# A change to a kernel

A Trainium2 kernel in Tile. Each change is traced through the code before it is run; then its result is given, and at the end why.

## The kernel

This version passes the check below. Parts that the changes do not touch are left out, as marked.

~~~python
from bisect import bisect_right
from contextlib import ExitStack
import concourse.bass as bass
import concourse.tile as tile
from concourse import mybir
from concourse._compat import with_exitstack
from concourse.masks import make_identity
F32 = mybir.dt.float32
F32R = mybir.dt.float32r
F16 = mybir.dt.float16
BF = mybir.dt.bfloat16
I32 = mybir.dt.int32
# ... lines 13 to 18 left out
P = 128
# ... lines 20 to 27 left out
class Counted:
    def __init__(self, engine):
        self.engine, self.cycles, self.done = engine, 0, []
    def add(self, i, to, moving):
# ... lines 32 to 39 left out
        self.done.append((self.cycles, i.ins.name))
# ... lines 41 to 50 left out
SL = 17
CAP = SL * P
SLF = 13
FRONT = 256
BACK = CAP + P + 256
REGIONS = ((0, 3), (19, 3), (41, 3), (64, 3), (82, 2), (96, 3))
REGION = tuple(k for k, (_, n) in enumerate(REGIONS) for _ in range(n))
NARROW = ((0,), (0, 1), (0, 1), (1, 2), (1, 2), (2,), (2, 3), (3,), (3, 4), (3, 4), (4, 5), (4, 5), (5, 6), (5, 6),
          (6, 7), (6, 7), (7,))
WHOLE = 2
CUT = 8
STEPS2 = {"first": (9.3, 9.35, 9.4, 11.3, 11.35, 17.4),
          "second": (16.35, 17.5, 17.55, 18.8, 18.85, 25.9),
          "f": (-4, 5),
          "marks": 3,
          "h": (25.95, 25.96, 26.2, 28.2, 28.25, 29, 29.01, 33.4, 34.56),
          "d": ((34.6, 35.6, 12), (35.82, 36.7, 12), (42.91, 43.3, 30), (43.4, 45.2, 11), (45.32, 45.95, 7)),
          "second0": (12.3, 12.35, 12.4, 12.5, 12.6, 12.65),
          "sums0": (12.45, 12.55),
          "busy": ((0.3, 40), (9.02, 12)),
          "copy": 0.1,
          "tail": 0.1,
          "move": (3.3, 3.6, 12.4),
          "warm": (9, 6),
          "w2": 17.05}
LAST2 = {1: {"d": ((34.6, 35.6, 12), (35.82, 36.7, 10), (42.91, 45, 42), (46, 46.9, 8))},
         0: {"h": (25.95, 25.96, 27.02, 27.1, 27.2, 28.5, 28.51, 28.55, 28.56),
             "d": ((30.1, 43.1, 72),)}}
FIRST2 = {0: {"h": (28.36, 28.37, 28.45, 28.6, 28.65, 34.41, 34.42, 34.48, 34.56)}}
STEPS3 = {"f": -13,
          "marks": -5,
          "q": (-19, -17.27, -3.5, -2),
          "s": (1.9, 2.2, 2.35, 2.4, 5.6, 5.7, 9.5),
          "round": 0.9,
          "r": (16.7, 16.7, 16.72, 16.75, 19.25, 19.3, 16.71, 16.73, 20.5, 20.6),
          "t": (16.74, 16.78, 16.79),
          "d": ((19.5, 22.5, 7), (22.8, 26.2, 5)),
          "y": (26.6, 26.7, 26.8, 29.5, 29.6),
          "x": 30}
LAST3 = {1: {"r": (16.7, 16.7, 16.72, 16.75, 16.76, 16.83, 16.71, 16.73, 20.3, 20.5),
             "d": ((19.5, 22.5, 6), (33.5, 33.8, 6)),
             "y0": 26.6, "y": (34.4, 34.41, 34.42, 34.43, 34.44)},
         0: {"s": (-0.31, -0.27, -0.22, -0.15, 3.4, 3.45, 9.5),
             "r": (16.9, 16.9, 16.92, 16.99, 17.38, 17.39, 16.91, 16.93, 17.425, 17.427),
             "t": (16.97, 17.1, 17.11),
             "d": ((19.5, 22.5, 6), (22.8, 26.2, 6)),
             "y0": 24.9, "y": (26.6, 26.7, 26.8, 29.5, 29.6)}}
@with_exitstack
def kernel_body(
    ctx: ExitStack,
    tc: tile.TileContext,
    x: bass.AP,
    x_t: bass.AP,
    w1_t: bass.AP,
    src: bass.AP,
    dst: bass.AP,
    etype: bass.AP,
    layers,
    out: bass.AP,
):
    nc = tc.nc
    N, D = x.shape
    R = layers[0]["W"].shape[0]
    E = src.shape[0]
    NB = (N + P - 1) // P
    NP = NB * P
    DT = D // P
    HALF = D // 2
    l1, l2 = layers
    H1 = l1["H"]
    F1 = D // H1
    EP = 125
    ET = E // EP
    assert EP * ET == E and D % P == 0 and H1 == 4 and l2["H"] == 1 and R == 3
    RW = D + 4
# ... lines 126 to 132 stand in the diff
    LL = FRONT + E + BACK
    NK = (NB - 1) * SL + SLF
    V, S, G, T = nc.vector, nc.scalar, nc.gpsimd, Counted(nc.tensor)
    OOB = float(1 << 20)
    dram = ctx.enter_context(tc.tile_pool(name="fdram", bufs=1, space=DRAM))
    keep = ctx.enter_context(tc.tile_pool(name="keep", bufs=1))
    first_rows = {0: 0, 1: 1, 2: 2}
    ed_d = dram.tile([4, LL], F32, name="ed_d")
    dr_d = dram.tile([1, LL], BF, name="dr_d")
    tab1 = dram.tile([NP * R, RW], F32, name="ftab1")
    tab2 = dram.tile([NP * R, RW], F32, name="ftab2")
    xb_d = dram.tile([NP + P, D], F32, name="xb_d")
    q1_d = dram.tile([NP + P, H1 * R * 3], BF, name="q1_d")
    qv_d = [dram.tile([(e + 1) * P * R, H1], F32, name=f"qv{i}_d") for i, e in enumerate(QENDS)]
    w2_d = dram.tile([R * DT * P, 2 * D], F32, name="w2_d")
    ident = keep.tile([P, P], F32, name="fident")
    make_identity(nc, ident)
    row = keep.tile([P, P], F32, name="frow")
    G.iota(row, pattern=[[1, P]], base=0, channel_multiplier=0, allow_small_or_imprecise_dtypes=True)
    col = keep.tile([P, 1], F32, name="fcol")
    G.iota(col, pattern=[[0, 1]], base=0, channel_multiplier=1, allow_small_or_imprecise_dtypes=True)
    rel3 = keep.tile([P, R, 3], F32, name="rel3")
    for r in range(R):
        V.memset(rel3[:, r, :], float(r))
    starts = keep.tile([1, 2, 32], I32, name="starts")
    V.memset(starts, 0)
    n_all = keep.tile([P, NB + 1], F32, name="n_all")
    V.memset(n_all, 0.0)
    s_all = keep.tile([P, NB + 1], F32, name="s_all")
    V.memset(s_all, 0.0)
    cols = keep.tile([P, NB + 1], F32, name="cols")
    V.tensor_copy(cols[:, 0:1], col)
    bad = keep.tile([1, 2], F32, name="bad")
    flag = keep.tile([1, 1], I32, name="flag")
    ridx = keep.tile([P, NB, SL], I32, name="ridx")
    rfirst = keep.tile([P, len(first_rows), SL], I32, name="rfirst")
    dl = keep.tile([P, NB, SL], F32, name="fdl")
    rel = keep.tile([P, NB, SL], F32, name="rel")
    pall = keep.tile([P, NB, SL, H1], F32, name="pall")
    q2f = keep.tile([P, NB, R], F32, name="q2f")
    wkq2 = keep.tile([P, DT, 2 * R], F32, name="wkq2")
    WA, WB = 2 * RW, RW + H1 * R
    PIECES1 = [(0, i * HW, HW) for i in range(4)] + [(1, 0, HW), (1, HW, WB - HW)]
    PIECES2 = [(i * HW, min(HW, 2 * (D + R) - i * HW)) for i in range(4)]
    K2, Q2 = (0, 4, 1), (2, 3, 5)
    def split3(to, q, work, shape):
        c = work.tile(shape, F32, name="c3", bufs=2)
        V.tensor_copy(to[0], q)
        V.tensor_sub(c, q, to[0])
        V.tensor_copy(to[1], c)
        c2 = work.tile(shape, F32, name="c3", bufs=2)
        V.tensor_sub(c2, c, to[1])
        V.tensor_copy(to[2], c2)
    class Buffers:
        def __init__(self, more):
            w = [("W", i) for i in range(R * DT)]
            self.waiting = w[:4] + [("x", 0)] + w[4:DT] + [("x", 1)]
            for m in range(DT // 2, R * DT // 2):
                self.waiting += w[2 * m:2 * m + 2] + [("T", 2 * m), ("T", 2 * m + 1)]
            self.waiting.append(("x", 2))
            self.rows = [t[:, :D] for t in share] + more
            self.spare = list(range(6)) + [7] + list(range(len(share), len(self.rows)))
            self.at = {}
            self.go()
        def __getitem__(self, key):
            return self.rows[self.at[key]]
        def free(self, *key):
            self.spare.append(self.at.pop(key))
            self.go()
        def go(self):
            while self.waiting and (self.spare or self.waiting[0][0] == "x"):
                kind, i = key = self.waiting.pop(0)
                if kind == "x" and i < 2:
                    x_load(i, share[6 + 2 * i])
                    continue
# ... lines 208 to 226 left out
    def x_split(b, to):
        xt[b] = to
        raw = xs.pop(b).rearrange("p (t n) -> p t n", t=DT)
        if packed(b):
            n = P // 2
            S.copy(to[:, 0, :, :n], raw[:, :, :n])
            V.tensor_sub(to[:, 0, :, n:], raw[:, :, :n], to[:, 0, :, :n].bitcast(F32))
            return
        S.copy(to[:, 0], raw)
        V.tensor_sub(to[:, 1], raw, to[:, 0].bitcast(F32))
    def prepare(work, pools, wide, half):
        def tile_(dt):
            return work.tile([EP, ET], dt, name="e", bufs=6)
        di, si, ti = tile_(I32), tile_(I32), tile_(I32)
# ... lines 241 to 253 left out
        def store(to, t):
            G.dma_start(to[FRONT:FRONT + E].rearrange("(p t) -> p t", p=EP), t)
        dB = tile_(F32)
        V.tensor_scalar(dB, di, BIG, None, op0=ALU.mult)
        store(ed_d[1], dB)
        G.dma_start(ed_d[:, :FRONT], front)
        n = BACK // FRONT
        G.dma_start(ed_d[:, FRONT + E:].rearrange("r (c k) -> r c k", c=n),
                    pad[:, None, :].to_broadcast([4, n, FRONT]))
        G.dma_start(dr_d[:, :FRONT], padb)
        G.dma_start(dr_d[:, FRONT + E:].rearrange("r (c k) -> r c k", c=n),
# ... lines 265 to 268 left out
        V.scalar_tensor_tensor(rx, si, float(R), ti, op0=ALU.mult, op1=ALU.add)
# ... lines 270 to 273 left out
        G.dma_start(win, bass.AP(tensor=c.tensor, offset=c.offset, ap=[[ET, EP], [1, ET + P]]))
# ... lines 275 to 312 left out
    def heads(t, r):
        k, r = divmod(r, WHOLE)
        return (weights[k][s][:, t, r * RW:(r + 1) * RW].rearrange("p (h f) -> p h f", h=H1) for s in range(2))
    def weights_kq(buf, work, psum, kqr, kqs, split, piece, rows_out, more):
        V.memset(kqs, 0.0)
        V.tensor_copy(kqs[:, :, 0:8], kqr.rearrange("p t s h -> p t (s h)"))
        def warm(n):
            bank = psum.tile([P, 512], F32, name="bank", bufs=2)
            for _ in range(n):
                T.matmul(bank[:, :P], ident, ident, start=True, stop=True)
        parts = {}
        def parted(i, engine):
            r, t = divmod(i, DT)
            hi, lo = (w[:, :, :F1] for w in heads(t, r))
            own = buf["W", i].rearrange("p (h f) -> p h f", h=H1)
            S.copy(hi, own)
            engine.tensor_sub(lo, own, hi.bitcast(F32))
        def turn(m):
            r, t = divmod(2 * m, DT)
            made = parts[m] = []
            if r == 0:
                for i in range(2):
# ... lines 335 to 339 left out
                    made.append(pt)
            for i in range(2):
                if r == 0:
                    to = work.tile([P, DT // 2, 2 * P], F32, name="t", bufs=4)
                    (V.tensor_copy if i else S.copy)(
# ... lines 345 to 347 left out
                else:
                    made.append(buf["T", 2 * m + i].rearrange("p (f n) -> p f n", f=DT // 2))
            for c in range(2):
                i = 2 * m + c
                parted(i, V if (c if r < 2 else i % 3 == 2) else G)
                buf.free("W", i)
        prod = {}
        def product(m):
            r, t = divmod(2 * m, DT)
# ... lines 357 to 362 left out
            S.copy(sm, pk[:, :P])
            prod[m] = r, t, sm
        def place(r, t, sm):
# ... lines 366 to 372 left out
            k, o = divmod(r, WHOLE)
# ... lines 374 to 429 left out
    def slot(k):
        return divmod(k - SLF + SL, SL) if k >= SLF else (0, k)
# ... lines 432 to 435 left out
    def gather_rows(to, tab, b, j):
# ... lines 437 to 439 left out
        return G.indirect_dma_start(out=to, out_offset=None, in_=tab, in_offset=_index(i[:, j:j + 1]),
# ... lines 441 to 471 left out
        nc.sync.dma_start(nx, at(ed_d, 1, n * P, [[0, P], [1, 1]], r0))
        dw = work.tile([SL, P], F32, name="dw", bufs=1)
        nc.sync.dma_start(dw[:n], at(ed_d, 1, 0, [[P, n], [1, P]], r0))
        c_st[b] = nx, dw
    def a_load(pre, b):
        s = a_st[b] = {}
        r0 = start(b, regs)
        s["T"] = edge_rows[b % 2]
        nc.sync.dma_start(s["T"][:3 * SL], at(ed_d, 0, 0, [[LL, 3], [P, SL], [1, P]], r0))
    def s_load(b, parts):
        s = a_st[b]
        r0 = start(b, regs)
        s["sT"] = []
        a = 0
        for t in parts:
            n = min(t.shape[-1] // P, SL - a)
            nc.sync.dma_start(t[:, :n * P], at(dr_d, 0, a * P, [[0, P], [1, n * P]], r0))
            s["sT"] += [t[:, i * P:(i + 1) * P] for i in range(n)]
            a += n
        s["parts"] = [t[:, :t.shape[-1] // P * P] for t in parts]
    def q_at(b):
        a_st[b]["at"] = nodes(b, q1_d)
    def q_load(b, to):
        a_st[b]["q"] = to
        nc.sync.dma_start(to, a_st[b].pop("at"))
    def feature_rows(t):
        if t < H1:
            return [(0, t * F1, P)]
        o = P - (F1 - P)
        return [(0, (2 * (t - H1)) * F1 + P, F1 - P), (o, (2 * (t - H1) + 1) * F1 + P, F1 - P)]
    def second_weights(r, f, n):
        w = w2_d[r * DT * P:(r + 1) * DT * P, :].rearrange("(t p) (s f) -> p s t f", p=P, s=2)
        for s in range(2):
            nc.scalar.dma_start(weights[0][s].bitcast(F32)[:, :, r * RW + f:][:, :, :n], w[:, s, :, f:f + n])
    def second_kq(c):
        to, n = ((D, 4), (RW + D, 2))[c]
        hi, lo = (w[:, :, to:to + n] for w in weights[0])
        a = wkq2[:, :, 4 * c:4 * c + n]
        V.tensor_copy(hi, a)
        V.tensor_sub(lo, a, hi.bitcast(F32))
    def narrow(b, p):
        return b < 1 and p < 2
    def d_products(groups, due):
        turns = 0
        a = 0
        while a < len(groups):
            b, p = groups[a]
            at_ = [(p, banks[(turns + i) % len(banks)]) for i in range(2 if (b, p) == (0, 0) else 1)]
            turns += len(at_)
            a += len(at_)
            terms = ((0, 0), (0, 1)) if packed(b) else ((0, 0), (1, 0), (0, 1)) if narrow(b, p) else ((0, 0), (0, 1), (1, 0))
            at_ = [(p + i, po) for i, (p, po) in enumerate(at_)]
            for t in range(DT):
                if t in ((2, 4, 5) if len(at_) > 1 else (2,) if (b, p) == (0, 2) else (3,) if (b, p) == (1, 3) else ()):
                    yield
                for i, (s, w) in enumerate(terms):
                    for p, po in at_:
                        k, f, n = PIECES1[p]
                        to, by = po[:, :n], weights[k][w][:, t, f:f + n]
                        if narrow(b, p):
                            to = po[:, :2 * F1].rearrange("p (h f) -> p h f", h=2)
                            by = by.rearrange("p (h f) -> p h f", h=2)[:, :, :F1]
                        elif b < 1 and p == len(PIECES1) - 1:
                            to, by = po[:, :n + H1], weights[k][w][:, t, f:f + n + H1]
                        T.matmul(to, xt[b][:, s, t, :], by, start=(t == 0 and i == 0),
                                 stop=(t == DT - 1 and i == len(terms) - 1))
            due += [(b, p, po) for p, po in at_]
            yield
    asked = []
    def d_row(o, q, b, p, po):
        n = P // 2
        if narrow(b, p):
            o, po = (x.rearrange("p (h f) -> p h f", h=2) for x in (o[:, :HW], po[:, :2 * F1]))
            S.copy(o[:, :, :F1], po)
# ... lines 546 to 556 stand in the diff
            q1s = q.tile([P, H1 * R, 3], BF, name="q1s", bufs=2)
# ... lines 558 to 565 stand in the diff
                qv = q.tile([P, R, H1], F32, name="qv", bufs=2)
# ... lines 567 to 573 stand in the diff
                key = q.tile([P, H1], F32, name="key1", bufs=1)
                V.tensor_copy(key, po[:, HW + H1 * R:HW + H1 * R + H1])
                to = tab1[b * P * R:(b + 1) * P * R, :].rearrange("(p r) (h f) -> p r h f", r=R, h=H1)
                nc.sync.dma_start(to[:, 0, :, F1], key)
    def stretches(rows, at_, a, e):
        i = a
        while i < e:
            c = at_(i) % len(rows)
            k, c = rows[c]
            n = 1
            while i + n < e and rows[at_(i + n) % len(rows)][0] is k and rows[at_(i + n) % len(rows)][1] == c + n:
                n += 1
            yield i, i + n, k[:, c:c + n, :]
            i += n
    def phase1(pre, work, psum, left, due, more):
        st = a_st
        b2r = share[5][:, :D]
        nc.sync.dma_start(b2r, l2["b"][None, :].to_broadcast([P, D]))
        banks[:] = [psum.tile([P, 512], F32, name=f"po{i}", bufs=1) for i in range(2)]
        outs = [share[i][:, c * HW:(c + 1) * HW] for i in range(3) for c in range(2)]
        def a_index(b):
            s = st[b]
            t = s["pi"] = work.tile([P, 64], F32, name="pi", bufs=2)
            for i in range(2):
                for j in range(4):
                    V.transpose(t[32 * j:32 * j + 32, 32 * i:32 * i + 32],
                                s["T"][32 * i:32 * i + 32, 32 * j:32 * j + 32])
        def a_index2(b):
            pT = st[b]["pi"]
            c = SL
            V.tensor_scalar(dl[:, b, :], pT[:, c:2 * c], 1.0 / BIG, n_all[:, b:b + 1], op0=ALU.mult,
                            op1=ALU.subtract)
            inv = work.tile([P, SL], F32, name="inv", bufs=2)
            V.tensor_scalar(inv, dl[:, b, :], float(P), OOB, op0=ALU.is_ge, op1=ALU.mult)
            V.tensor_add(ridx[:, b, :], pT[:, 0:SL], inv)
            if b in first_rows:
                V.tensor_scalar(rfirst[:, first_rows[b], :], ridx[:, b, :], NP * R - 1, None, op0=ALU.min)
            V.tensor_copy(rel[:, b, :], pT[:, 2 * c:3 * c])
            if b < GQ:
                at_q = work.tile([P, SL], F32, name="at_q", bufs=1)
# ... lines 614 to 631 stand in the diff
                                     in_offset=_index(queries(b)[:, j:j + 1]), bounds_check=(QENDS[k] + 1) * P * R - 1,
                                     oob_is_err=False)
        counts = work.tile([32, 32], F32, name="counts", bufs=1)
        V.memset(counts, 0.0)
        def c_next(b):
            nx, dw = c_st.pop(b)
            k = slots(b)
            n, m = (n_all[:, b + c:b + c + 1] for c in (0, 1))
            lim = work.tile([P, 1], F32, name="lim", bufs=2)
            V.tensor_scalar(lim, n, float(P), float(N), op0=ALU.add, op1=ALU.min)
            V.tensor_scalar(m, nx, 1.0 / BIG, lim, op0=ALU.mult, op1=ALU.min)
            own = work.tile([P, 1], F32, name="own", bufs=2)
            V.tensor_scalar(own, m, BIG, None, op0=ALU.mult)
            V.tensor_scalar(dw[:k], dw[:k], own[:k], 0.0, op0=ALU.is_lt, op1=ALU.add, accum_out=counts[:k, 0:1])
            line = work.tile([32, 32], F32, name="line", bufs=1)
            V.transpose(line, counts)
            cnt = work.tile([1, 1], F32, name="cnt", bufs=2)
            V.tensor_reduce(cnt, line[0:1, :], AX.X, ALU.add)
            c, m = (slice(b + i, b + i + 1) for i in (0, 1))
            V.tensor_scalar(s_all[0:1, m], cnt, s_all[0:1, c], float(E), op0=ALU.add, op1=ALU.min)
            V.tensor_copy(starts[0:1, 0, m], s_all[0:1, m])
            V.tensor_copy(starts[0:1, 1, m], n_all[0:1, m])
            low = work.tile([P, 1], I32, name="low", bufs=2)
            V.tensor_scalar(low, n_all[:, m], col, None, op0=ALU.add)
            V.tensor_single_scalar(low, low, P - 1, op=ALU.bitwise_and)
            V.tensor_copy(cols[:, m], low)
        def a_last():
            more = work.tile([1, 1], F32, name="more", bufs=1)
            V.tensor_single_scalar(more, n_all[0:1, NB:NB + 1], float(N), op=ALU.is_lt)
            V.tensor_add(bad[:, 0:1], bad[:, 0:1], more)
        def s_load1(b):
            if b == GB:
                s_load(b, [shared[:, 7:9, :].rearrange("p n f -> p (n f)").bitcast(BF)[:, :CAP]])
            elif b == NB - 1:
                s_load(b, [work.tile([P, D], F32, name="xr", bufs=1).bitcast(BF), work.tile([P, D], BF, name="w2j", bufs=1)])
            else:
                s_load(b, [work.tile([P, CAP], BF, name="sT", bufs=2)])
        def q_load1(b):
            q_load(b, work.tile([P, H1 * R * 3], BF, name="q1", bufs=4))
        def a_q(b):
            s = st[b]
            a = 0
            for t in s["parts"]:
                n = min(t.shape[-1], CAP - a)
                V.tensor_scalar(t[:, :n], t[:, :n], cols[:, b:b + 1], None, op0=ALU.is_equal)
                a += n
        def a_oh(b):
            s = st[b]
            s["oh"] = work.tile([P, SL, R * 3], F32, name="oh", bufs=2)
            V.tensor_tensor(s["oh"], rel[:, b, :, None].to_broadcast([P, SL, R * 3]),
                            rel3.rearrange("p r s -> p (r s)")[:, None, :].to_broadcast([P, SL, R * 3]),
                            op=ALU.is_equal)
        def a_q2(b):
            s = st[b]
            pq = psum.tile([P, 2, 512], F32, name="pq", bufs=2)
            nq = H1 * R * 3
            hs = (SL + 1) // 2
            for j in range(SL):
                T.matmul(pq[:, j // hs, (j % hs) * nq:(j % hs + 1) * nq], s["sT"][j],
                         s["q"], start=True, stop=True)
            s["pq"] = pq
        def a_q3(b):
            s = st[b]
            pq = s["pq"]
            nq = H1 * R * 3
            hs = (SL + 1) // 2
            tq = work.tile([P, SL, H1, R * 3], F32, name="tq", bufs=1)
            for c in range(2):
                n = min(hs, SL - c * hs)
                V.tensor_tensor(tq[:, c * hs:c * hs + n],
                                pq[:, c, :n * nq].rearrange("p (j h k) -> p j h k", j=n, h=H1),
                                s["oh"][:, c * hs:c * hs + n, None, :].to_broadcast([P, n, H1, R * 3]), op=ALU.mult)
            V.tensor_reduce(pall[:, b], tq, AX.X, ALU.add)
        spare = {NB - 2: dict(name="kq2", bufs=1), NB - 1: dict(name="w2hl", bufs=1)}
        def d_load(b):
            n = {GB + 1: 8, GB + 2: 6}.get(b, 7 if b % 2 else None)
# ... lines 708 to 723 left out
        def w_load(i):
            if i == 0:
                for s, name in ((0, "k"), (1, "q")):
                    nc.sync.dma_start(kq2[:, s, :], l2[name].rearrange("f h -> h f").to_broadcast([P, D]))
            r, t = divmod(i, DT)
            w2[i] = share[3][:, :D]
            for p, at, n in feature_rows(t):
                nc.scalar.dma_start(w2[i][p:p + n], l2["W"][r, at:at + n, :])
        def w_split(i):
            w = w2.pop(i)
            r, t = divmod(i, DT)
            if r < WHOLE:
                hl = work.tile([P, 2, D], F32R, name="w2hl", bufs=1)
                S.copy(hl[:, 0, :], w)
                V.tensor_sub(hl[:, 1, :], w, hl[:, 0, :].bitcast(F32))
            for s in range(2):
                j = work.tile([P, D], BF, name="w2j", bufs=1)
                V.scalar_tensor_tensor(j, w, 1.0, kq2[:, s, :], op0=ALU.mult, op1=ALU.mult,
                                       accum_out=wkq2[:, t, (Q2 if s else K2)[r]:][:, 0:1])
            if r < WHOLE:
                w2[i] = hl
        def w_store(i):
            nc.sync.dma_start(w2_d[i * P:(i + 1) * P, :].rearrange("p (s f) -> p s f", s=2), w2.pop(i).bitcast(F32))
        def pad_rows():
            o = share[3]
            V.memset(o, 0.0)
            nc.sync.dma_start(q1_d[NP:, :], o[:, :H1 * R * 3 // 2].bitcast(BF))
        outs_used = []
        ev = {}
        def when(n, f, *a):
            ev.setdefault(n, []).append((f, a))
        TAIL = 6 * (GB - 1)
        S0 = 10
        when(8, pad_rows)
        when(9, G.memset, pall[:, :GQ], 0.0)
        for b in range(NB):
            c = S0 + 5 * b
            when(c - 3 if b else S0 - 1, c_load, work, b)
            when(c - 2 if b else S0 - 1, a_load, pre, b)
            when(c + 1, a_index, b)
            when(c + 2, a_index2, b)
            when(c + 1, c_next, b)
            q = max(c + 1, 6 * b + 2)
            if b < GB:
                k = (q, q, q, q + 3, q + 3, q + 4, q + 5)
            else:
                q = max(c + 2, 6 * GB + 4 + 2 * (b - GB))
                e = 6 * NB - 5 + b - GB
                k = (q, 6 * NB - 14 + b - GB, 6 * NB - 5, q + 5, e, e, e)
            for n, f in zip(k, (s_load1, q_at, q_load1, a_q, a_oh, a_q2, a_q3)):
                if b >= GQ:
                    when(n, f, b)
            if b > 1:
                t, e = {2: (2, 4), 3: (3, 10), GB: (TAIL - 8, TAIL - 3), GB + 1: (TAIL - 7, TAIL), GB + 2: (TAIL - 6, TAIL - 2), GB + 3: (TAIL - 5, TAIL - 1)}.get(
                    b, (6 * b - 11, 6 * b - 8))
                if b > 2:
                    when(t, d_load, b)
                when(e, d_split, b)
            when(9 * b // 2 + 2, p_load, b)
            when(9 * b // 2 + 5, p_plus, b)
        when(S0 + 5 * NB, a_last)
        for i in range(R * DT):
            when(6 * (2 + i), w_load, i)
            when(6 * (2 + i) + 2, w_split, i)
            if i < WHOLE * DT:
                when(6 * (2 + i) + 4, w_store, i)
        for p, (r, f, n) in enumerate(((0, 0, HW), (0, HW, D - HW), (1, 0, HW), (1, HW, D - HW))):
            when(TAIL + 4 * p + 5, second_weights, r, f, n)
        for c in range(2):
            when(TAIL + 10 + 8 * c, second_kq, c)
        for n in range(2, max(max(ev), 6 * NB) + 1):
            if n < 10:
                more(2)
            for f, a in ev.get(n, ()):
                f(*a)
            next(left, None)
# ... lines 800 to 806 stand in the diff
    def w2_load(i):
        t, p = divmod(64 * i, P)
        nc.sync.dma_start(w2_rows()[p:p + 64, t], l2["W"][WHOLE, 64 * i:64 * i + 64, :])
    def phase2(work, psum):
        bias1 = work.tile([P, F1], F32, name="fbias1", bufs=1)
        def bias_load():
            for h in range(H1):
                nc.sync.dma_start(bias1[32 * h:32 * h + 32],
                                  l1["b"][None, h * F1:(h + 1) * F1].to_broadcast([32, F1]))
        ring = [(shared, i) for i in range(9)] + [(extra, i) for i in range(NX)]
        banks[:] = [psum.tile([P, 512], F32, name=f"po{i}", bufs=1) for i in range(2)]
        rows = [work.tile([P, RW], F32, name=f"r2_{i}", bufs=1) for i in range(WHOLE)]
        tails = [work.tile([P, 4], F32, name=f"t2_{i}", bufs=1) for i in range(2)]
        for t in [t[:, D:] for t in rows] + tails:
            V.memset(t, 0.0)
            V.memset(t[:, 1:2], 1.0)
        als = [work.tile([P, SL + 2, H1], F32, name=f"al{i}", bufs=1) for i in range(2)]
        near = [work.tile([P, SL, H1], F32, name=f"near{i}", bufs=1) for i in range(2)]
        for t in als + near:
            V.memset(t, 0.0)
        st = {}
        blk = {}
        landed = {}
        def row_at(k):
            t, i = ring[k % len(ring)]
            return t[:, i, :]
        def gather(k):
            b, j = slot(k)
            i = gather_rows(row_at(k), tab1, b, j)
            paced(i, 2, b, j, -5.5)
            landed[b, j] = i.ins.name
        def part(b, u):
            return (0, CUT) if u == 0 else (CUT, slots(b))
        slot_node = work.tile([P, SL, 32], F32, name="slot_node", bufs=1)
        share_of = work.tile([P, 4, len(REGIONS)], F32, name="share_of", bufs=1)
        pairs = []
        def constants():
            low = work.tile([P, 1], I32, name="low5", bufs=1)
            V.tensor_copy(low, col)
            V.tensor_single_scalar(low, low, 31, op=ALU.bitwise_and)
            V.memset(share_of, 0.0)
            for k, (first, n) in enumerate(REGIONS):
                w, c = divmod(first, 32)
                j = REGION.index(k)
                for t, (f, e) in enumerate(((c, 32), (0, c))):
                    if f == e:
                        continue
                    V.tensor_copy(slot_node[:, j:j + n, f:e],
                                  row[:, None, 32 * (w + t) + f:32 * (w + t) + e].to_broadcast([P, n, e - f]))
                    pairs.append((w + t, k))
                    if c == 0:
                        V.memset(share_of[:, w, k:k + 1], 1.0)
                    else:
                        V.tensor_single_scalar(share_of[:, w + t, k:k + 1], low, float(c),
                                               op=ALU.is_lt if t else ALU.is_ge)
        def f_load(b, u):
            a, e = part(b, u)
            f = st["f", b, u] = exbuf.tile([H1 * (SL - CUT), W3 + 1], F32, name="f", bufs=2)
            nc.sync.dma_start(f[:H1 * (e - a)], at(ed_d, 3, a * P - REACH - 1, [[P, e - a], [0, H1], [1, W3 + 1]],
                                                   start(b, regs)))
        def alpha(b, u):
            if u == 0:
                st["a", b] = work.tile([P, SL, H1], F32, name="a", bufs=2)
            a = st["a", b]
            i, e = (0, CUT + 1) if u == 0 else (CUT + 1, slots(b))
            for i_, e_, g in stretches(ring, lambda j: base(b) + j, i, e):
                key = g.rearrange("p n (h f) -> p n h f", h=H1)[:, :, :, F1]
                V.tensor_add(a[:, i_:e_], pall[:, b, i_:e_], key)
                V.memset(key, 1.0)
            V.scalar_tensor_tensor(als[b % 2][:, 1 + i:1 + e], a[:, i:e], NEG_SLOPE, a[:, i:e], op0=ALU.mult, op1=ALU.max)
            al, to = als[b % 2], near[b % 2]
            n = max(i, 1)
            V.tensor_copy(to[:REACH, n - 1:e - 1], al[:REACH, 1 + n:1 + e])
            n = min(e, SL - 1)
# ... lines 881 to 887 left out
        def scan(b, u):
# ... lines 889 to 898 left out
            S.activation(e, e, AF.Exp)
# ... lines 900 to 914 left out
        def sums(b, u, half=None):
# ... lines 916 to 921 left out
            for j in range(n if half == 1 else a, n if half == 0 else e):
                k = REGION[j]
                c, o = divmod(k, 2)
# ... lines 925 to 932 left out
        to2, part2 = (pall[:, c * 7:(c + 1) * 7].rearrange("p b j h -> p (b j h)")[:, :NB * SL].rearrange(
# ... lines 934 to 946 left out
        def e_y(b):
            s = blk[b]
            acc = s["acc"][:, :, :HW].rearrange("p c (o f) -> p c o f", o=2)
# ... lines 950 to 968 left out
        def e_plus(b, part):
            s = blk[b]
            y, acc = s["y"], s["acc"][:, :, :HW].rearrange("p c (o f) -> p c o f", o=2)
            at_ = s["pairs"]
            for i in range(len(at_))[part]:
                w, k = at_[i]
                V.scalar_tensor_tensor(y[:, w], acc[:, k // 2, k % 2, :F1], s["zs"][:, w, k:k + 1],
                                       y[:, w] if w in [x for x, _ in at_[:i]] else bias1, op0=ALU.mult, op1=ALU.add)
            if part.stop is None:
                for w in set(range(4)) - {x for x, _ in at_}:
# ... lines 979 to 981 left out
        def e_x(b):
# ... lines 983 to 985 left out
            S.activation(s["ey"], s["y"], AF.Relu, scale=-1.0)
            S.activation(s["ey"], s["ey"], AF.Exp, scale=-1.0)
        def busy(n):
            po = banks[0]
            for _ in range(n):
                T.matmul(po[:, :P], ident, ident, start=True, stop=True)
# ... lines 992 to 1004 left out
        def high_parts(s, c):
            hT = s["hT"].rearrange("p s t (w i) -> p s t w i", i=32)
            pt = s["pt"][:, c].rearrange("p (w h i) -> p h w i", h=H1, i=32)
            if c == 0:
                S.copy(hT[:, 0, :H1], pt)
                return
            for to, rest in rests(s, 0):
                S.copy(to, rest)
        def low_parts(s, c):
# ... lines 1014 to 1018 left out
            for (to, rest), (high, _) in zip(rests(s, 1), rests(s, 0)):
# ... lines 1020 to 1044 left out
        def d_products(b):
            s = blk[b]
            hT = s["hT"]
            for p, (f, n) in enumerate(PIECES2):
                po = s["po", p] = banks[p % 2]
                i = 0
                for t in range(DT):
                    for k, w in ((0, 0), (0, 1), (1, 0)):
                        T.matmul(po[:, :n], hT[:, k, t, :], weights[0][w][:, t, f:f + n], start=(i == 0),
# ... lines 1054 to 1061 left out
        def d_row(b, p):
            s = blk[b]
            po = s["po", p]
            r, c = divmod(p, 2)
            n = HW if c == 0 else D + 1 - HW
            S.copy(rows[r][:, c * HW:c * HW + n], po[:, :n])
            if b == NB - 1:
                f = slice(c * HW, (c + 1) * HW)
# ... lines 1070 to 1072 left out
        def d_tail(b, p):
            s = blk[b]
            po = s.pop(("po", p))
            n = D + 1 - HW
            if p == 1:
                t = tails[b % 2]
                V.tensor_copy(t[:, 0:1], po[:, n:n + 1])
                V.tensor_copy(q2f[:, b, 0:2], po[:, n + 1:n + 3])
                nc.sync.dma_start(s["rows"][:, WHOLE, D:], t)
            if p == 3:
                V.tensor_copy(q2f[:, b, 2:3], po[:, n:n + 1])
        ev = []
        def when(k, f, *a):
            ev.append((k, len(ev), f, a))
# ... lines 1087 to 1095 left out
        for b in range(NB):
# ... lines 1097 to 1114 left out
            for i, (a, e, m) in enumerate(steps["d"]):
                for j in range(m):
                    when(at_0 + a + (e - a) * j / m, d_part, b)
                    n += 1
                    for p in range(4):
                        if n == 18 * (p + 1):
                            when(at_0 + a + (e - a) * j / m + steps["copy"], d_row, b, p)
# ... lines 1122 to 1127 left out
        for k, _, f, a in sorted(ev, key=lambda e: e[:2]):
# ... lines 1129 to 1131 left out
    def phase3(work, psum):
# ... lines 1133 to 1168 left out
        V.tensor_single_scalar(near, dl, 255.0, op=ALU.min)
# ... lines 1170 to 1180 left out
        asked = work.tile([P, NB, SL], F32, name="asked", bufs=1)
        V.scalar_tensor_tensor(asked, rel, 256.0, near, op0=ALU.mult, op1=ALU.add)
        for j in range(SL):
            if wide[j]:
                V.tensor_single_scalar(asked[:, :, j], asked[:, :, j], -16.0 * wide[j], op=ALU.add)
# ... lines 1186 to 1196 left out
        hi = work.tile([P, 1], I32, name="hi", bufs=1)
        V.tensor_copy(hi, col)
        V.tensor_single_scalar(hi, hi, 16, op=ALU.bitwise_and)
# ... lines 1200 to 1216 left out
        def a_q(b):
            s = blk[b]
            s["qd"] = work.tile([P, R, P], F32, name="qd", bufs=1)
            for r in range(R):
                S.activation(s["qd"][:, r], ident, AF.Copy, scale=q2f[:, b, r:r + 1])
# ... lines 1222 to 1225 left out
        def a_q3(b, a, e):
# ... lines 1227 to 1230 left out
            for j in range(a, e):
# ... lines 1232 to 1234 left out
                V.scalar_tensor_tensor(junk, node[:, :, :n], asked[:, b, j:j + 1], q[:, :, n0:n0 + n],
# ... lines 1236 to 1261 left out
        def a_exp(b):
            e = blk[b]["e"]
            S.activation(e, e, AF.Exp)
# ... lines 1265 to 1299 left out
        def r_own(b, c):
# ... lines 1301 to 1303 left out
            S.activation(s["A"][:, c], s["acc"][0][:, c, :HALF], AF.Identity, scale=half[:, 1:2])
# ... lines 1305 to 1322 left out
        def r_x(b):
            y = blk[b]["y"] = xbs[b % len(xbs)]
            S.activation(y, y, AF.Copy, scale=blk[b]["zz"][:, 0:1])
# ... lines 1326 to 1330 left out
        def w2_high(t):
            S.copy(w2h[t], w2[:, t, :])
# ... lines 1333 to 1343 left out
        def r_high(b, c):
# ... lines 1345 to 1348 left out
            S.copy(halves(s["AT"][:, f]), halves(s["turned", c][:, :HALF])[:, :, ::-1, :])
# ... lines 1350 to 1410 left out
        def e_sd(b):
            sd = blk[b]["sd"]
            S.activation(sd, sd, AF.Sqrt)
        spare = work.tile([1, 1], F32, name="spare", bufs=1)
        V.memset(spare, 1.0)
        def e_ready(f):
            S.activation(spare, spare, f)
        def e_low(b):
# ... lines 1419 to 1421 left out
            s["low"] = work.tile([P, 1], F32, name="low", bufs=2)
            V.scalar_tensor_tensor(s["low"], s["mv"][:, 0:1], -1.0, sd, op0=ALU.mult, op1=ALU.mult)
        def e_out(b):
# ... lines 1425 to 1427 left out
            if b < NB - 1:
                S.activation(y, y, AF.Identity, bias=s["low"], scale=s["sd"])
            else:
                V.tensor_scalar(y[:, HALF:], y[:, HALF:], s["sd"], s["low"], op0=ALU.mult, op1=ALU.add)
                S.activation(y[:, :HALF], y[:, :HALF], AF.Identity, bias=s["low"], scale=s["sd"])
# ... lines 1433 to 1435 left out
            stored.append(i.ins)
        ev = []
        def when(k, f, *a):
            ev.append((k, len(ev), f, a))
# ... lines 1440 to 1476 left out
        ev.append((0.9, -1, lambda: windows2(windows()), ()))
        for k, _, f, a in sorted(ev, key=lambda e: e[:2]):
            f(*a)
    with tc.manual_schedule():
        with tc.tile_pool(name="share", bufs=1) as pool:
# ... lines 1482 to 1486 left out
            with tc.tile_pool(name="wbuf", bufs=1) as wbuf:
                weights[0] = [wbuf.tile([P, DT, WA], F32R, name=f"wa{s}") for s in "HL"]
                with tc.tile_pool(name="wrest", bufs=1) as wrest, tc.tile_pool(name="pre", bufs=1) as pre:
                    weights[1] = [wrest.tile([P, DT, WB + H1], F32R, name=f"wb{s}") for s in "HL"]
                    due = []
                    last = [GB, GB + 2, GB + 3, GB + 1]
                    left = d_products([(b, p) for r in range(R) for b in range(2) for p in (2 * r, 2 * r + 1)]
                                      + [(b, p) for b in range(2, GB) for p in range(6)]
                                      + [(b, p) for p in range(6) for b in last], due)
                    for i in range(2):
                        edge_rows.append(pre.tile([64, P], F32, name=f"T{i}"))
# ... lines 1498 to 1500 left out
                    def more(n):
                        for _ in range(n):
# ... lines 1503 to 1505 left out
                    ) as psum:
# ... lines 1507 to 1512 left out
                        banks[:] = [psum.tile([P, 512], F32, name=f"po{i}") for i in range(2)]
                        outs = [share[i][:, c * HW:(c + 1) * HW] for i in (6, 8) for c in range(2)]
                        shown = []
                        def rows_out(n):
                            while len(due) > n:
                                d_row(outs[len(shown) % 4], work, *due.pop(0))
                                shown.append(0)
# ... lines 1520 to 1525 left out
                    ) as psum:
                        pools.append(psum)
# ... lines 1528 to 1549 left out
):
    nc = tc.nc
    N, D = x.shape
    R = layers[0]["W"].shape[0]
    E = src.shape[0]
    NB = (N + P - 1) // P
# ... lines 1556 to 1578 left out
    rec = const.tile([P, NS, 4], I32, name="rec")
    dl = const.tile([P, NS], F32, name="dl")
    first = const.tile([P, NS], F32, name="first")
    dest = const.tile([P, NS], I32, name="dest")
    rec_d = dram.tile([P * NS, 4], I32, name="rec_d")
# ... lines 1584 to 1597 left out
    def attention_weights(ly, w, kq, work, psum):
        H = ly["H"]
        for r in range(R):
            for t in range(DT):
                wT = work.tile([P, DT, P], F32, name="wT")
                for g in range(2):
# ... lines 1604 to 1606 left out
                    nc.scalar.copy(wT[:, 3 * g:3 * g + 3, :].rearrange("p a b -> p (a b)"), pt[:, :3 * P])
                pk = psum.tile([P, 512], F32, name="po", bufs=4)
# ... lines 1609 to 1611 left out
                nc.scalar.copy(w[:, t, r, :, HALF:HALF + H], pk[:, :2 * H].rearrange("p (s h) -> p s h", s=2))
# ... lines 1613 to 1619 left out
    def dense(ly, block, w, rows, tab, qtab, work, psum, before=None):
# ... lines 1621 to 1627 left out
        for b in range(NB):
# ... lines 1629 to 1633 left out
            for g in range(2):
# ... lines 1635 to 1637 left out
                nc.scalar.copy(xT[:, 3 * g:3 * g + 3, :].rearrange("p a b -> p (a b)"), pt[:, :3 * P])
            qt = work.tile([P, R, 4], F32, name="qt", bufs=2)
            for r in range(R):
                o = rows[n_rows % 3]
                n_rows += 1
                for c in range(2):
                    po = psum.tile([P, 512], F32, name="po", bufs=4)
                    for t in range(DT):
                        nc.tensor.matmul(po[:, :CW], xT[:, t, :], w[:, t, r, c, :CW],
                                         start=(t == 0), stop=(t == DT - 1))
                    if H == 1:
                        to, feats = o[:, c * HALF:(c + 1) * HALF], po[:, :HALF]
                    else:
                        to = o[:, c * HC * (F + 1):(c + 1) * HC * (F + 1)].rearrange(
                            "p (h f) -> p h f", h=HC)[:, :, :F]
                        feats = po[:, :HALF].rearrange("p (h f) -> p h f", h=HC)
                    nc.scalar.copy(to, feats)
                    if c == 0:
                        nc.scalar.copy(o[:, RW - H:RW], po[:, HALF:CW])
                    else:
                        got = po[:, HALF:CW]
                        nc.scalar.copy(qt[:, r, :], got if H == 4 else got.to_broadcast([P, 4]))
                nc.sync.dma_start(tab[r * NP + b * P:r * NP + (b + 1) * P, :], o)
            nc.sync.dma_start(qtab.rearrange("(r n) h -> n r h", r=R)[b * P:(b + 1) * P], qt)
    def count_edges(prep):
        srci = prep.tile([EP, ET], I32, name="srci")
        dsti = prep.tile([EP, ET], I32, name="dsti")
        eti = prep.tile([EP, ET], I32, name="eti")
        for t, a in ((dsti, dst), (srci, src), (eti, etype)):
            nc.scalar.dma_start(t, a.rearrange("(p t) -> p t", p=EP))
        pad = prep.tile([P, NS, 4], I32, name="pad")
# ... lines 1669 to 1672 left out
        blk = prep.tile([EP, ET], I32, name="blk")
        nc.vector.tensor_single_scalar(blk, dsti, 7, op=ALU.logical_shift_right)
        erec = prep.tile([EP, ET, 4], I32, name="erec")
# ... lines 1676 to 1697 left out
    def place_edges(prep, psum, erec, oh, s, cnt, below, ones):
# ... lines 1699 to 1701 left out
        ni = prep.tile([P, NB], I32, name="ni")
# ... lines 1703 to 1717 left out
        pi = prep.tile([EP, ET], I32, name="pi")
        nc.vector.tensor_copy(pi, place)
        lo = prep.tile([EP, ET], I32, name="lo")
        hi = prep.tile([EP, ET], I32, name="hi")
        nc.vector.tensor_single_scalar(lo, pi, P - 1, op=ALU.bitwise_and)
        nc.vector.tensor_single_scalar(hi, pi, 7, op=ALU.logical_shift_right)
        to = prep.tile([EP, ET], I32, name="to")
        nc.vector.scalar_tensor_tensor(to, lo, float(NS), hi, op0=ALU.mult, op1=ALU.add)
        scattered = []
        for t in range(ET):
# ... lines 1728 to 1731 left out
            scattered.append(i.ins)
# ... lines 1733 to 1749 left out
        nc.vector.scalar_tensor_tensor(last, sb, float(P), last, op0=ALU.mult, op1=ALU.add)
# ... lines 1751 to 1768 left out
    def edges(ly, tab, qtab, agg, work, psum):
# ... lines 1770 to 1837 left out
        def sums(k):
            s = st[k]
            po = psum.tile([P, 2, 512], F32, name="po", bufs=2)
            if H == 1:
                c = RW // 2
                for i in range(2):
                    nc.tensor.matmul(po[:, i, :c], s["sw"][:, 0, :], s["g"][:, i * c:(i + 1) * c],
                                     start=True, stop=True)
            else:
                c = F + 1
                for h in range(H):
                    j = h % 2
                    nc.tensor.matmul(po[:, h // 2, j * c:(j + 1) * c], s["sw"][:, h, :],
                                     s["g"][:, h * c:(h + 1) * c], start=(j == 0), stop=(j == 1),
                                     skip_group_check=True)
            s.update(po=po)
        def gather_up(k):
# ... lines 1855 to 1857 left out
            if H == 1:
                nc.vector.scalar_tensor_tensor(
                    acc.rearrange("p (c f) -> p c f", c=2), old.rearrange("p (c f) -> p c f", c=2), s["sc"],
                    s["po"][:, :, :AW // 2], op0=ALU.mult, op1=ALU.add)
            else:
                c = F + 1
                for h in range(H):
                    nc.vector.scalar_tensor_tensor(
                        acc[:, h * c:(h + 1) * c], old[:, h * c:(h + 1) * c], s["sc"][:, h:h + 1],
                        s["po"][:, h // 2, (h % 2) * c:(h % 2 + 1) * c], op0=ALU.mult, op1=ALU.add)
# ... lines 1868 to 1926 left out
    with tc.tile_pool(name="ework", bufs=2) as work, tc.tile_pool(name="epsum", bufs=2, space=PSUM) as psum:
        w2, kq2 = load_weights(l2)
        edges(l1, tab1, qtab1, agg1, work, psum)
    with tc.tile_pool(name="dwork2", bufs=2) as work, tc.tile_pool(name="dpsum2", bufs=2, space=PSUM) as psum:
        bias1 = spread_bias(l1, work)
        def h_block(b):
# ... lines 1933 to 1936 left out
            low = work.tile([P, D], F32, name="low", bufs=2)
            nc.vector.tensor_scalar(low[:n], y[:n], 0.0, None, op0=ALU.min)
            nc.scalar.activation(low[:n], low[:n], AF.Exp)
# ... lines 1940 to 1943 left out
            nc.vector.scalar_tensor_tensor(h[:n], low[:n], -1.0, y[:n], op0=ALU.add, op1=ALU.add)
# ... lines 1945 to 1947 left out
    with tc.tile_pool(name="ework2", bufs=2) as work, tc.tile_pool(name="epsum2", bufs=2, space=PSUM) as psum:
        edges(l2, tab2, qtab2, agg2, work, psum)
    with tc.tile_pool(name="fwork", bufs=3) as work:
        bias2 = spread_bias(l2, work)
        for b in range(NB):
# ... lines 1953 to 1968 left out
            low = work.tile([P, 1], F32, name="low")
            nc.vector.scalar_tensor_tensor(low[:n], mv[:n, 0:1], -1.0, sd[:n], op0=ALU.mult, op1=ALU.mult)
            o = work.tile([P, D], F32, name="o")
            nc.scalar.activation(o[:n], y[:n], AF.Identity, bias=low[:n], scale=sd[:n])
# ... lines 1973 to 2007 left out
~~~

## The check

Each version is built for the chip and then run in the instruction-level simulator with its race detector on. The run must end, and the outputs must be finite and agree with the reference within bounds. A version can fail by a data race, a semaphore race, a deadlock, NaN or inf, wrong values, a read of memory that it has not written, or a refusal by the build. The simulator fills memory that was never written with NaN and refuses most reads of bytes that still belong to an earlier tile. Tile gives a tile its slot at its first write; tiles of one tag take their slots in the order in which the code first writes them, while other ready work may be reordered; a deadlock over slots is found when the kernel is built. The race detector takes semaphore waits and drains, with what follows from them, as order. Queue order serves between TensorE's matmuls and transposes, except in the row-tile case below; on another engine it does not order a compute instruction's write after an earlier compute instruction's read, whatever the distance. It also counts as data races, when nothing orders them, two engines on one PSUM bank and 32-partition quadrant, reads included; two matmuls from different row tiles of one tiling mode into one bank and quadrant; and two Pool instructions in which different Q7 cores both read or both write the same 16 partitions, the cores being counted from each operand's start partition. A wait on an engine's compute instruction covers its earlier compute instructions. Most reads of SBUF or PSUM bytes last written under another tensor's name are refused, padding included.

## Change 1, to the kernel above

~~~diff
--- before.py
+++ after.py
@@ -126,7 +126,7 @@
     HW = RW // 2
     EARLY = 6
     GB = NB - 4
-    QENDS = [b for b in (2, 6, 11, 15) if b < GB - 1]
+    QENDS = [b for b in (2, 5, 8, 12, 17) if b < GB - 1]
     GQ = QENDS[-1] + 1 if QENDS else 0
     NX = 14
     CW = F1 + 1
@@ -546,11 +546,13 @@
             to = tab1[b * P * R:(b + 1) * P * R, p * HW:(p + 1) * HW].rearrange("(p r) (h f) -> p r h f", r=R, h=2)
             nc.sync.dma_start(to[:, 0, :, :F1], o[:, :, :F1])
             return
-        S.copy(o[:, :HW], po[:, :HW])
         if packed(b):
             low = share[4][:n, :PIECES1[p][2]]
             S.copy(low, po[n:, :PIECES1[p][2]])
-            G.tensor_add(o[:n, :HW], o[:n, :HW], low[:, :HW])
+            V.tensor_add(o[:n, :HW], po[:n, :HW], low[:, :HW])
+            S.copy(o[n:, :HW], po[n:, :HW])
+        else:
+            S.copy(o[:, :HW], po[:, :HW])
         to = tab1[b * P * R:(b + 1) * P * R, :].rearrange("(p r) f -> p r f", r=R)
         nc.sync.dma_start(to[:, p // 2, p % 2 * HW:(p % 2 + 1) * HW], o[:, :HW])
         if p == len(PIECES1) - 1:
@@ -558,8 +560,8 @@
             q1 = po[:, HW:HW + H1 * R]
             if packed(b):
                 q1 = q.tile([P, H1 * R], F32, name="q1p", bufs=1)
-                S.copy(q1, po[:, HW:HW + H1 * R])
-                G.tensor_add(q1[:n], q1[:n], low[:, HW:])
+                V.tensor_add(q1[:n], po[:n, HW:HW + H1 * R], low[:, HW:])
+                S.copy(q1[n:], po[n:, HW:HW + H1 * R])
             split3([q1s[:, :, i] for i in range(3)], q1, q, [P, H1 * R])
             nc.sync.dma_start(q1_d[b * P:(b + 1) * P, :], q1s.rearrange("p k s -> p (k s)"))
             if b < GQ:
@@ -567,7 +569,7 @@
                 S.copy(qv.rearrange("p r h -> p h r"), q1.rearrange("p (h r) -> p h r", h=H1))
                 for e, to in zip(QENDS, qv_d):
                     if b <= e:
-                        nc.sync.dma_start(to[b * P * R:(b + 1) * P * R, :].rearrange("(p r) h -> p (r h)", r=R),
+                        (G if b <= QENDS[0] else nc.sync).dma_start(to[b * P * R:(b + 1) * P * R, :].rearrange("(p r) h -> p (r h)", r=R),
                                           qv.rearrange("p r h -> p (r h)"))
                 asked.append(b)
             if b < 1:
@@ -614,18 +616,19 @@
                 V.tensor_scalar(at_q, dl[:, b, :], n_all[:, b:b + 1], float(R), op0=ALU.add, op1=ALU.mult)
                 V.tensor_add(at_q, at_q, rel[:, b, :])
                 V.tensor_add(queries(b), at_q, inv)
+                numbered.append(b)
         def queries(b):
-            i = (b + 12) % GQ
-            c = NB - 1 - i // 4
-            return pall[:, c].rearrange("p j h -> p (j h)").bitcast(I32)[:, i % 4 * SL:(i % 4 + 1) * SL]
+            c, i = divmod(4 * NB - GQ + b, H1)
+            return pall[:, c].rearrange("p j h -> p (j h)").bitcast(I32)[:, i * SL:(i + 1) * SL]
+        numbered = []
         wanted = [(b, j) for b in range(GQ) for j in range(slots(b))]
-        def q_gather(n):
-            for _ in range((7 * n + 7) // 3 - 7 * n // 3):
+        def q_gather():
+            for _ in range(3):
                 if not wanted:
                     return
                 b, j = wanted[0]
                 k = min(i for i, e in enumerate(QENDS) if b <= e)
-                if QENDS[k] not in asked:
+                if QENDS[k] not in asked or b not in numbered:
                     return
                 wanted.pop(0)
                 G.indirect_dma_start(out=pall[:, b, j, :], out_offset=None, in_=qv_d[k],
@@ -800,7 +803,7 @@
             while len(due) > (n < 6 * NB - EARLY - 1):
                 d_row(outs[len(outs_used) % len(outs)], work, *due.pop(0))
                 outs_used.append(0)
-            q_gather(n)
+            q_gather()
         assert not wanted
     def w2_rows():
         return extra.rearrange("p n f -> p (n f)")[:, :DT * D].rearrange("p (t f) -> p t f", t=DT)
~~~

### Trace

1. The hunks, in order.
 - `QENDS`: candidates (2, 6, 11, 15) become (2, 5, 8, 12, 17). This moves `GQ`, the number and sizes of the `qv_d` tensors, the reach of the `pall[:, :GQ]` memset, and which blocks take `a_q3`.
 - `d_row`, feature part: for a packed block, the full copy plus Pool add becomes a Vector add from PSUM for rows below `n`, and a Scalar copy for rows from `n`.
 - `d_row`, `q1p`: the same rewrite on 12 columns.
 - `qv` stores: issued from Pool when `b <= QENDS[0]`.
 - `a_index2`/`queries`: new slot formula in `pall`, a `numbered` list, `q_gather` at three per turn gated on `numbered`.
 - Call site: `q_gather()`.

2. Sizes. N is not printed. `pt[:, :3 * P]` taken twice suggests DT = 6 and D = 768, so RW = 772, HW = 386, R = 3. The printed `part2` views hold 7·68 = 476 columns for `NB * SL`, so NB is at most 28. For 17 to survive `b < GB - 1`, NB must be at least 23. NB = 24 is worked (GB = 20, GQ = 18); NB = 22 is checked beside it (GQ = 13).

3. Feature hunk. Is every element of `o` still produced? `low = share[4][:64, :w]` is written by `S.copy(low, po[n:, ...])`. Then `V.tensor_add(o[:n, :HW], po[:n, :HW], low[:, :HW])` fills rows 0 to 63 and `S.copy(o[n:, :HW], po[n:, :HW])` fills 64 to 127. The old code gave the same sum in the low rows and the same plain copy in the high rows. The store of all 128 rows reads only bytes written under `o`.

4. Are the operands legal? The Vector add has one PSUM and one SBUF input; the Trainium skill's PSUM page forbids only a second tensor input from PSUM. All three operands start at partition 0, so the different-quadrant hang on its Vector page does not arise. The output is fp32 in SBUF. The Scalar copies for rows from `n` start at partition 64 on both sides. Pool no longer computes here and never touched PSUM.

5. Can Vector and Scalar collide in the bank of `po`? The Vector add needs `low`, so the copy that reads `po[n:]` for `low` is finished first. The following Scalar copy reads partitions 64 to 127 while Vector reads 0 to 63. These are different quadrants, so even an overlap is clean; Tile moreover serializes two engines within one bank. The next matmul into that bank is a tracked write after both reads.

6. `q1p`: for p = 5 the piece is WB − HW = 784 − 386 = 398 wide, so `low[:, HW:]` has 12 columns, matching `po[:n, HW:HW + H1 * R]`. Rows 0 to 63 come from Vector and 64 to 127 from Scalar. `split3` then reads a fully written tile.

7. Pool-issued `qv` stores. Blocks 0 to 2 store to every `e` with `b <= e`, five destinations. Source and destination are both F32, so no cast occurs, and Pool may issue plain DMAs. Could a gather read `qv_d[k]` before those stores land, both being on Pool? Queue order would not suffice. Tile tracks the DRAM tile, and its generated wait is on the store's full completion. `asked.append(b)` follows the stores in trace order, so the dependency is recorded. The `qv` slot (bufs=2) is likewise released by the stores' completion. Every wait points to earlier traced work, so no cycle appears.

8. `queries` for NB = 24: index = 96 − 18 + b. b = 0 gives 78, c = 19, i = 2, columns 34:51. b = 9 gives 87, c = 21, i = 3, columns 51:68. b = 17 gives 95, c = 23, i = 3. All lie inside 68 columns and are distinct. Block 19 and up lies above the gather targets 0 to 17 and the memset `pall[:, :18]`. For NB = 22, GQ = 13: b = 0 gives 75, c = 18, also above.

9. Are query slots overwritten before their gathers are issued? `a_q3` writes `pall[:, b]` for b ≥ 18. For 19 the start is max(106, 116) = 116, so `a_q3` is at 121. For 20 to 23 it is at 139, 140, 141, 142. Query writes come at `a_index2`, n = 12 + 5b: 12, 57 for b = 9, 97 for b = 17.

10. Gather pace. The number of gathers is 13 + 17·17 = 302. Some pacing lines are left out, so the exact turn at which block 17 is asked cannot be fixed. Printed bounds help: `d_split` for b sits at 6b − 8, and `due` is drained completely from n = 137, so block b ends near 6b to 6b + 7. Take the late end, 17 at about 109. Blocks 0 to 2 (47 gathers) go from about n = 22 and need 16 turns; 3 to 5 (51) need 17; 6 to 8 need 17; 9 to 12 (68), asked by about 79, end near 102. Blocks 13 to 17 (85) need 29 turns, 109 to 137. That precedes 139, and block 20 holds only queries 2 to 5, gone long before. Queries 14 to 17 in block 23 last until 142. Thus `assert not wanted` holds before the loop's last n of 144.

11. Does the new gate matter? A gather for b needs `b in numbered`, so its offsets are written before it is traced. Block 0 is numbered at n = 12, after the memset at n = 9, so no gather is traced before the zeroing. Rows skipped as out of bounds keep zero. `numbered` is bound before any event runs.

12. Bounds. Node starts grow by at most 128 per block through `lim`, so a valid index is below (b + 1)·128·3, inside `qv_d[k]`, whose end is at least b. `bounds_check` names the same size. Blocks with b ≥ GQ still receive `s_load1`, `q_load1` and `a_q3`, so `pall` is complete for phase 2.

13. Weighing. The riskiest access is a query slot in `pall[:, 19:]` being overwritten by `a_q3` before its gather; the `e = 6 * NB - 5 + b - GB` times close it, with a few turns in hand even on the late estimate. The remaining doubt is the left-out pacing. The packed rewrite keeps values and coverage. The forecast is that the version passes.

Verdict before the run: it passes the check (chance of passing: 87 in 100).

### Result

The version passed the check.

## Why change 1 passed

A near version read memory that it had not written, or went out of bounds:

~~~text
RuntimeError: Attempt to read data for sbuf tensor pall_99 (id: 20) accessed memory that's uninitialized
~~~

From that version to this one:

~~~diff
--- before.py
+++ after.py
@@ -617,7 +617,9 @@
                 V.tensor_add(at_q, at_q, rel[:, b, :])
                 V.tensor_add(queries(b), at_q, inv)
+                numbered.append(b)
         def queries(b):
             c, i = divmod(4 * NB - GQ + b, H1)
             return pall[:, c].rearrange("p j h -> p (j h)").bitcast(I32)[:, i * SL:(i + 1) * SL]
+        numbered = []
         wanted = [(b, j) for b in range(GQ) for j in range(slots(b))]
         def q_gather():
@@ -627,5 +629,5 @@
                 b, j = wanted[0]
                 k = min(i for i, e in enumerate(QENDS) if b <= e)
-                if QENDS[k] not in asked:
+                if QENDS[k] not in asked or b not in numbered:
                     return
                 wanted.pop(0)
~~~

The riskiest place is a gather's offset read. `queries(b)` lives in `pall` blocks beyond those that `G.memset, pall[:, :GQ]` zeroes, so until `V.tensor_add(queries(b), at_q, inv)` runs those bytes are unwritten. Two independent clocks meet there: `asked` follows the products of the range's last block, while the offsets follow `a_index2`, at turn 12 + 5b.

`d_split` for block 2 sits at turn 4, so range 0 can be asked by about turn 12; the exact turn depends on left-out lines. Asked before turn 12, it meets block 0's offsets unwritten; asked at turn 12, three gathers a turn pass block 0's 13 and reach block 1 at turn 16, one turn before its offsets at 17. The near version tested only `QENDS[k] not in asked`. Its message, an uninitialized read of `pall_99`, fits a gather traced before its offsets; the message does not name the instruction or block. The two versions differ only in `numbered.append(b)`, the list, and `or b not in numbered`. The append stands after the write, so in this version no gather is traced before the write, and Tile then orders the pair. The rule, that a gather's unwritten offsets may as a rule not be read, is the checker's.

At the other end, for NB = 24, the query slots in blocks 20 to 23 are overwritten by `a_q3` only from turn 139, and `assert not wanted` held when the kernel was built.

The trace in hindsight. The forecast was right. Step 11 decided it: "a gather for b needs `b in numbered`, so its offsets are written before it is traced". Recounted: 13 + 17·17 = 302 gathers; index 78 for b = 0 and 95 for b = 17; `a_q3` at 139 to 142.

Step 10 rested on left-out pacing and a late estimate. On that estimate the gate would never bind: block 8 would be asked near 55 and numbered at 52. The near run therefore points to earlier asking, which only adds room before `a_q3`. Step 11 did not ask whether asking can precede numbering. NB = 24 was assumed. The pass settles the pacing doubt in the simulator; a chip was not run.

To carry over. When a change speeds up or re-ranges a consumer that is gated on one producer, list every operand it reads, index operands included, and check that the gate also covers the turn at which each one is written.
